# A change to a kernel

A Trainium2 kernel in raw Bass. Each change is traced through the code before it is run; then its result is given, and at the end why.

## The inputs

The reference program's inputs, by name, type and shape:

~~~text
x: float32 [16, 128, 256]
ctx_1024: float32 [16, 128, 256]
mask_1x1xSxS2_if1: int32 [1, 1, 128, 128]
mask_BxSxS2_fk0: float32 [16, 128, 128]
g_xattn: float32 [2]
g_ffn: float32 [2]
L0_xattn_Wq: float32 [256, 256]
L0_xattn_bq: float32 [256]
L0_xattn_Wk: float32 [256, 256]
L0_xattn_bk: float32 [256]
L0_xattn_Wv: float32 [256, 256]
L0_xattn_bv: float32 [256]
L0_xattn_Wo: float32 [256, 256]
L0_xattn_bo: float32 [256]
L0_ffn_Wg: float32 [8, 256, 256]
L0_ffn_Wu: float32 [8, 256, 256]
L0_ffn_Wd: float32 [8, 256, 256]
L0_ffn_Wr: float32 [256, 8]
L0_ffn_temperature: float32 [1]
L1_xattn_Wq: float32 [256, 256]
L1_xattn_bq: float32 [256]
L1_xattn_Wk: float32 [256, 256]
L1_xattn_bk: float32 [256]
L1_xattn_Wv: float32 [256, 256]
L1_xattn_bv: float32 [256]
L1_ffn_wg: float32 [256, 8]
L1_ffn_w1: float32 [8, 256, 1024]
L1_ffn_w2: float32 [8, 1024, 256]
~~~

## The kernel

This version passes the check below. Parts that the changes do not touch are left out, as marked.

~~~python
import math
from contextlib import ExitStack
import numpy as np
import concourse.bass as bass
from concourse import mybir
ALU = mybir.AluOpType
ACT = mybir.ActivationFunctionType
AX = mybir.AxisListType
F32 = mybir.dt.float32
F32R = mybir.dt.float32r
BF16 = mybir.dt.bfloat16
I32 = mybir.dt.int32
P = 128
B, S, D = 16, 128, 256
K2 = D // P
H, DH = 16, 16
T = B * S
GB = 4
G = B // GB
GT = GB * S
UNITS = 2 * B
E = 8
# ... lines 23 to 26 left out
NH = B // 2
PARTS = 4
# ... lines 29 to 31 left out
ROW = D + 4
# ... lines 33 to 40 left out
C_ID, C_TRI, C_ODD, C_IDX, C_REV, C_TOK, C_OWN, C_END = 0, 128, 256, 257, 257 + 128, 257 + 256, 257 + 272, 257 + 288
# ... lines 42 to 56 left out
        self.sem, self.per = sem, per
# ... lines 58 to 68 left out
        self.last = 0
# ... lines 70 to 73 left out
def block_kernel(nc, x, ctxT, maskf, mask0, gx, gf, wa0, bcols, bv0, bo0, w0, wrs, temp, wa1, bv1,
                 w1, w2, const, out, slots, kept):
    with ExitStack() as ctx:
        def sem(name):
            return ctx.enter_context(nc.semaphore(name))
        def sb(name, cols, dt=F32):
            return ctx.enter_context(nc.sbuf_tensor(name, [P, cols], dt))
        psum = ctx.enter_context(nc.psum_tensor("psum", [P, 8, 512], F32))
        ps = psum
        MX, ST, TL, GA, UP, DN = 0, 2, 4, 5, 6, 7
        x_all = sb("x_all", B * ROW).rearrange("p (t c) -> p t c", c=ROW)
        cst = sb("cst", C_N)
        ident = cst[:, C_ID:C_ID + P]
        neg_ident = sb("neg_ident", P)
        parity = sb("parity", 2)
        ones_r = sb("ones_r", P, F32R)
# ... lines 90 to 98 left out
        wr_raw = sb("wr_raw", 2 * K2 * E).rearrange("p (l k n) -> p l k n", l=2, k=K2)
# ... lines 100 to 122 left out
        wr = [w.rearrange("p (l k n) -> p l k n", l=2, k=K2) for w in pair(2 * K2 * P)]
# ... lines 124 to 142 left out
        def fcut(cols):
            wat[0] += cols
            assert wat[0] <= WORK, wat
            return work[:, wat[0] - cols:wat[0]]
# ... lines 147 to 185 left out
        p1T = fcut(GT).rearrange("p (b q) -> p b q", b=GB)
        lg1T = fcut(GT)
# ... lines 188 to 194 stand in the diff
        xn_a = [fcut(D) for _ in range(GB)]
        stB = fcut(6 * GB).rearrange("p (n s) -> p n s", s=6)
# ... lines 197 to 202 left out
        raw4 = [fcut(4096).rearrange("p (a n) -> p a n", a=2) for _ in range(2)]
        xd = [fcut(D) for _ in range(2)]
# ... lines 205 to 209 left out
        def reciprocal_root(dve, step, var, r, t):
            step(dve.tensor_scalar(t, var, EPS, None, ALU.add))
            step(dve.tensor_scalar(r.bitcast(I32), t.bitcast(I32), -0.5, float(0x5f3759df), ALU.mult, ALU.add))
            for _ in range(3):
                step(dve.tensor_tensor(u := scratch[:, 0:r.shape[1]], r, r, ALU.mult))
                step(dve.scalar_tensor_tensor(u, u, -0.5, t, ALU.mult, ALU.mult))
                step(dve.scalar_tensor_tensor(r, u, 1.5, r, ALU.add, ALU.mult))
        def alone(eng):
            eng.sem_inc(s_passed, 1)
        s_mask0 = sem("mask0_loaded")
        s_const, s_small, s_bias = sem("const_loaded"), sem("small_loaded"), sem("column_biases_loaded")
# ... lines 221 to 223 left out
        s_setup = Steps(sem("vector_setup_step"), 0)
        s_wa_hi, s_wa_lo = sem("attn_weights_high"), sem("attn_weights_low")
# ... lines 226 to 231 stand in the diff
        k_hi, k_lo, k_m = sem("k_high"), sem("k_low"), sem("k_masked")
        v_ok = sem("v_ready")
# ... lines 234 to 240 left out
        vs = Steps(sem("vector_step"), 0)
# ... lines 242 to 253 left out
        def signal(name, per):
            sg[name] = Signal(sem(name), per)
# ... lines 256 to 268 stand in the diff
        s1, s1m, m1 = sem("scores1_ready"), sem("scores1_masked"), sem("max1_ready")
        e1 = sem("probs1_ready")
        t1, p1_ok = sem("probs1_transposed"), sem("probs1T_ready")
        a1 = sem("attn1_ready")
        x3 = sem("x3_ready")
        l1, l1c, l1t = sem("logits1_ready"), sem("logits1_copied"), sem("logits1_transposed")
        ex1, r1e = sem("gate_shift_ready"), sem("gate_exp_ready")
        oh1, loc1, dest = sem("onehot_ready"), sem("places_ready"), sem("rows_ready")
        s_xs = [sem(f"{n}_slots_loaded") for n in ("first", "second", "other")]
        s_raw4 = [sem(f"expert1_weights_loaded{i}") for i in range(2)]
        w4_hi, w4_l1, w4_l2 = signal("expert1_high", 4), signal("expert1_w1_low", 2), signal("expert1_w2_low", 2)
# ... lines 280 to 305 left out
        def routed_at(b):
            return b // GB - 1 if b % GB == 0 and 0 < b // GB <= G else None
        def norm_at(b):
            if routed_at(b) is not None:
                h = b // 2 + 2
            elif b % 2 and routed_at(b - 1) is None:
# ... lines 312 to 315 left out
        def runs(n):
            return 0 <= n < NF
# ... lines 318 to 324 stand in the diff
                sp.dma_start(c_half[h % 2], ctxT[:, h * HT:(h + 1) * HT].rearrange("(k p) t -> p k t", p=P)
                             ).then_inc(s_c[h % 2], 16)
            def weights(m):
                sp.dma_start(wa0_raw[:, m, :, :], wa0[m].rearrange("(k p) n -> p k n", p=P)).then_inc(s_waraw[m], 16)
            def x_load(i, a, z):
                sp.dma_start(x_all[:, a:z, 0:D], x[a:z].rearrange("b s d -> s b d")).then_inc(s_x[i], 16)
# ... lines 331 to 344 left out
            for i, b in enumerate((bv0, bo0, bv1)):
                sp.dma_start(biasr[:, i * D:(i + 1) * D], b.rearrange("(a d) -> a d", a=1).to_broadcast([P, D])
                             ).then_inc(s_small, 16)
            sp.dma_start(wr_raw, wrs.rearrange("l (k p) e -> p l k e", p=P)).then_inc(s_small, 16)
            for a, i, n in ((gx, 0, 2), (gf, 2, 2), (temp, 4, 1)):
                sp.dma_start(scal[:, i:i + n], a.rearrange("(a d) -> a d", a=1).to_broadcast([P, n])
                             ).then_inc(s_small, 16)
# ... lines 352 to 386 left out
            def base_out(g):
                sp.wait_ge(x3, GB * g + GB)
# ... lines 389 to 451 left out
        def _(act):
# ... lines 453 to 524 left out
            def normalise_a(g):
                act.wait_ge(sa, g + 1)
                if g:
                    act.wait_ge(nat, GB * g)
                else:
                    act.wait_ge(x1t, B)
                for t in range(g * GB, (g + 1) * GB):
                    act.activation(xn_a[t % GB], x_all[:, t, 0:D], ACT.Identity, bias=shiftA[:, t:t + 1], scale=rstdA[:, t:t + 1]
                                   ).then_inc(na, 1)
            def ctx3_high(g):
                act.wait_ge(s_c3, g * 16 + 16)
                if g:
                    act.wait_ge(pk3, 2 * g)
                    act.wait_ge(pv3, 2 * g)
                act.activation(cT[0], c_in, ACT.Copy).then_inc(c3_hi, 1)
# ... lines 540 to 576 left out
            def logits_copy(g):
# ... lines 578 to 580 left out
                act.activation(lgT[0:E, :], ps[0:E, MX, :], ACT.Copy).then_inc(lgc, 1)
            for b in range(GB, STEPS):
                fa, fb = experts_of(b)
                nxt = (b + 1) // 2 + 1
                ahead, group, chosen = nxt < NH, routed_at(b), routed_at(b - 1)
# ... lines 586 to 630 left out
                if group is not None:
                    sigmoid_exp(group)
            w4_hi.credit(act)
            def split(g, i, a):
                act.wait_ge(s_raw4[i], 32 * g + 32)
                if not isinstance(g, int) or (g, i) != (0, 0):
                    act.wait_ge(d4.sem, d4.before(g, i + 1))
                act.activation(w4[i][0][:, a, :], raw4[i][:, a, :], ACT.Copy).then_inc(w4_hi.sem, 1)
            def xa_high(g):
                for c in range(2):
                    act.wait_ge(nat, GB * g + 2 * c + 2)
# ... lines 642 to 654 stand in the diff
                    if g:
                        act.wait_ge(a1, 2 * g)
                    act.activation(v1[:, 2 * c:2 * c + 2, :], ps[:, 2 + c, :].rearrange("p (b n) -> p b n", b=2), ACT.Copy
                                   ).then_inc(v1_ok, 1)
            def k1_evict(g):
                for m in range(2):
                    act.wait_ge(pk3, 2 * g + m + 1)
                    if g:
                        act.wait_ge(s1, g)
                    act.activation(k1[:, m, :], ps[:, m, :], ACT.Identity, bias=biasc[:, 6 + m:7 + m]).then_inc(k1_ok, 1)
            def q1_evict(g):
                for m in range(2):
                    act.wait_ge(pq3, 2 * g + m + 1)
                    act.activation(q1[:, m, :], ps[:, m, :], ACT.Identity, bias=bq1s[:, m:m + 1], scale=1.0 / 16
                                   ).then_inc(q1_ok, 1)
            def exponentials1(g):
                act.wait_ge(m1, g + 1)
                if g:
                    act.wait_ge(x3, GB * g)
                for b in range(GB):
                    act.activation(sc1[:, b, :], sc1[:, b, :], ACT.Exp, bias=nmax[:, b:b + 1], accum_out=sum1[:, b:b + 1]
                                   ).then_inc(e1, 1)
            def probs_copy(g):
                act.wait_ge(t1, g + 1)
                if g:
                    act.wait_ge(a1, 2 * g)
                act.activation(p1T, ps[:, 4, :].rearrange("p (b q) -> p b q", b=GB), ACT.Copy).then_inc(p1_ok, 1)
            def xb_high(g):
                for c in range(2):
                    act.wait_ge(nbt, GB * g + 2 * c + 2)
                    if g:
                        act.wait_ge(l1, g)
                    act.activation(two_seqs(xnT_b[0], c), in_bank(mix_banks(g) + c), ACT.Copy).then_inc(nb_hi, 1)
            def logits1_copy(g):
                act.wait_ge(l1, g + 1)
                if g:
                    act.wait_ge(l1t, g)
                act.activation(lg1T[0:E, :], ps[0:E, gate_bank(g), :], ACT.Copy).then_inc(l1c, 1)
            def gate_exp(g):
                act.wait_ge(ex1, g + 1)
                act.activation(r3[3], r3[2], ACT.Exp).then_inc(r1e, 1)
# ... lines 696 to 713 left out
            exponentials1(0)
            silu(28, 0)
            xa_high(1)
            h_high(28, 0)
            probs_copy(0)
            silu(28, 1)
            ctx3_high(1)
            h_high(28, 1)
            silu(29, 0)
            h_high(29, 0)
# ... lines 724 to 730 stand in the diff
            silu(30, 1)
            logits1_copy(0)
            h_high(30, 1)
            k1_evict(1)
            silu(31, 0)
            gate_exp(0)
            h_high(31, 0)
            q1_evict(1)
            silu(31, 1)
            normalise_a(2)
# ... lines 741 to 775 stand in the diff
                act.wait_ge(xd_t.sem, xd_t.now(g, i + 1))
                act.wait_ge(h1.sem, h1.before(g, 8 * i + 8))
# ... lines 778 to 790 left out
            def turn(g, last):
                for i in range(2):
                    nxt = (g, 1) if i == 0 else (g + 1, 0)
                    more = i == 0 or not last
# ... lines 795 to 809 left out
        def _(dve):
            su = s_setup
            def step(ins):
                dve.wait_ge(vs.sem, vs.done(ins))
            def weights_low(n):
                m = ORDER0[n]
                dve.wait_ge(s_wa_hi, n + 1)
                dve.tensor_tensor(wa[1][:, m, :, :], wa0_raw[:, m, :, :], wa[0][:, m, :, :], ALU.subtract).then_inc(s_wa_lo, 1)
# ... lines 818 to 840 left out
            def small_ready():
# ... lines 842 to 845 left out
                dve.wait_ge(su.sem, su.last)
# ... lines 847 to 849 left out
            def moments0(h):
# ... lines 851 to 853 left out
                dve.wait_ge(vs.sem, vs.last)
# ... lines 855 to 908 left out
            def o_low(b):
                dve.wait_ge(oT_hi, b + 1)
                dve.tensor_tensor(oT[1], front(TL), oT[0], ALU.subtract).then_inc(oT_lo, 1)
# ... lines 912 to 914 left out
            def add_residual(b):
# ... lines 916 to 918 left out
                dve.scalar_tensor_tensor(xo, ps[:, TL, 256:512], tgate[:, 0:1], xo, ALU.mult, ALU.add).then_inc(x1, 1)
# ... lines 920 to 934 left out
            def x1_low(b):
                dve.wait_ge(x1_hi, b + 1)
                sel = slice(b % GB * P, (b % GB + 1) * P)
                dve.tensor_tensor(xnF[b // GB % 2][1][:, :, sel], front(x1_bank(b)), xnF[b // GB % 2][0][:, :, sel],
                                  ALU.subtract).then_inc(x1_lo, 1)
# ... lines 940 to 944 left out
            def h_low(n, m):
                i = 2 * n + m
                dve.wait_ge(hh, i + 1)
                dve.tensor_tensor(hT[n % 2][1][:, m, :], gu[i % 2], hT[n % 2][0][:, m, :], ALU.subtract).then_inc(hl, 1)
            def accumulate(n, half):
# ... lines 950 to 955 left out
                for j in range(2):
                    t = 2 * half + j
                    ins = dve.scalar_tensor_tensor(x_all[:, g * GB + t, 0:D], ps[:, DN, j * D:(j + 1) * D],
# ... lines 959 to 965 left out
            def over_e(col):
                return col.rearrange("p (t o) -> p t o", o=1).to_broadcast([P, GB, E])
# ... lines 968 to 975 left out
            def routing_z(g):
                dve.wait_ge(lgt, g + 1)
# ... lines 978 to 983 stand in the diff
                seq(dve.scalar_tensor_tensor(rt[6], rt[1], 0.0, rt[6], ALU.is_le, ALU.mult))
                dve.wait_ge(r_inh, g + 1)
                seq(dve.tensor_scalar(rt[2], rt[2], 1.0, None, ALU.add))
                seq(dve.reciprocal(rt[2], rt[2]))
                seq(dve.tensor_scalar(rt[2], rt[2], -GOLD, None, ALU.add))
                dve.scalar_tensor_tensor(rt[3], rt[2], -1.0, rt[2], ALU.mult, ALU.max).then_inc(r_dist, 1)
            def zones(g):
                dve.wait_ge(r_in, g + 1)
                seq(dve.tensor_tensor(rt[4], rt[4], rt[6], ALU.mult))
                seq(dve.tensor_reduce(rs[0], r[4], AX.X, ALU.add))
# ... lines 994 to 1010 left out
            def stats_a(g, col):
                dve.wait_ge(ac, 2 * E * (g + 1))
                for b in range(GB):
                    vs.done(dve.bn_stats(stA[:, col + b, :], x_all[:, g * GB + b, 0:D]))
            def moments_a(g, col):
                dve.wait_ge(vs.sem, vs.last)
                for b in range(GB):
                    vs.done(dve.bn_aggr(mvA[:, g * GB + b, :], stA[:, col + b, :]))
                dve.wait_ge(vs.sem, vs.last)
            def root_a(first, groups):
                sel = slice(first * GB, (first + groups) * GB)
                reciprocal_root(dve, step, mvA[:, sel, 1:2].rearrange("p n o -> p (n o)"), rstdA[:, sel],
                                newtonA[:, 0:groups * GB])
                dve.scalar_tensor_tensor(shiftA[:, sel], mvA[:, sel, 0:1].rearrange("p n o -> p (n o)"), -1.0, rstdA[:, sel],
                                         ALU.mult, ALU.mult).then_inc(sa, groups)
# ... lines 1026 to 1036 left out
            dve.wait_ge(su.sem, su.last)
# ... lines 1038 to 1042 left out
            dve.wait_ge(s_small, 16 * 7)
# ... lines 1044 to 1073 left out
            for b in range(GB, STEPS):
                fa, fb = experts_of(b)
                nxt = (b + 1) // 2 + 1
                ahead, group, chosen = nxt < NH, routed_at(b), routed_at(b - 1)
# ... lines 1078 to 1140 left out
                    else:
                        q_low(nxt, TL)
                if runs(fb):
# ... lines 1144 to 1149 stand in the diff
                    else:
                        v_add(nxt, TL)
                if runs(fb):
                    h_low(fb, 1)
                if group is not None:
                    distance(group)
                if runs(fb - 1):
                    accumulate(fb - 1, 1)
            def xa_low(g):
                for c in range(2):
                    dve.wait_ge(na_hi, 2 * g + c + 1)
                    dve.tensor_tensor(two_seqs(xnT[1], c), in_bank(2 + c), two_seqs(xnT[0], c), ALU.subtract
                                      ).then_inc(na_lo, 1)
            def mask_and_max(g):
# ... lines 1164 to 1174 left out
            def attention_gates(g):
                dve.wait_ge(e1, GB * g + GB)
                step(dve.reciprocal(gsc, sum1))
                step(dve.tensor_scalar(gsc, gsc, tgate[:, 1:2], None, ALU.mult))
            def add_attention(g):
                for b in range(GB):
                    dve.wait_ge(a1, 2 * g + b // 2 + 1)
                    dve.wait_ge(xv, g * GB + b + 1)
                    xo = x_all[:, g * GB + b, 0:D]
                    dve.scalar_tensor_tensor(xo, ps[:, mix_banks(g) + b // 2, (b % 2) * D:(b % 2 + 1) * D], gsc[:, b:b + 1],
                                             xo, ALU.mult, ALU.add).then_inc(x3, 1)
            def moments_b(g):
                dve.wait_ge(x3, GB * g + GB)
                for b in range(GB):
                    vs.done(dve.bn_stats(stB[:, b, :], x_all[:, g * GB + b, 0:D]))
                dve.wait_ge(vs.sem, vs.last)
                for b in range(GB):
                    vs.done(dve.bn_aggr(mvB[:, b, :], stB[:, b, :]))
                dve.wait_ge(vs.sem, vs.last)
            def root_b(g):
                sel = slice(g * GB, (g + 1) * GB)
                r = x_all[:, sel, D:D + 1].rearrange("p n o -> p (n o)")
                reciprocal_root(dve, step, mvB[:, :, 1:2].rearrange("p n o -> p (n o)"), r, newtonB)
                dve.scalar_tensor_tensor(x_all[:, sel, D + 1:D + 2], mvB[:, :, 0:1], -1.0, x_all[:, sel, D:D + 1],
                                         ALU.mult, ALU.mult).then_inc(sb_ok, 1)
            def xb_low(g):
                for c in range(2):
                    dve.wait_ge(nb_hi, 2 * g + c + 1)
                    dve.tensor_tensor(two_seqs(xnT_b[1], c), in_bank(mix_banks(g) + c), two_seqs(xnT_b[0], c), ALU.subtract
                                      ).then_inc(nb_lo, 1)
            top, rank, gate, row, place = (r3s[i] for i in range(5))
            def over8(col):
                return col.rearrange("p (t o) -> p t o", o=1).to_broadcast([P, GB, E])
            def pick_expert(g):
                lp = ps[:, gate_bank(g), 0:GB * E].rearrange("p (b e) -> p b e", e=E)
                dve.wait_ge(l1t, g + 1)
                step(dve.tensor_reduce(top, lp, AX.X, ALU.max))
                step(dve.tensor_tensor(r3[0], lp, over8(top), ALU.is_equal))
                step(dve.tensor_tensor(r3[0], r3[0], cst[:, C_REV:C_REV + GB * E].rearrange("p (b e) -> p b e", e=E), ALU.mult))
# ... lines 1214 to 1222 stand in the diff
                dve.wait_ge(r1e, g + 1)
                step(dve.tensor_reduce(gate, r3[3], AX.X, ALU.add))
                step(dve.reciprocal(gate, gate))
                step(dve.tensor_scalar(x_all[:, g * GB:(g + 1) * GB, D + 2:D + 3], gate.rearrange("p (b o) -> p b o", o=1),
                                       tgate[:, 3:4], None, ALU.mult))
            def pick_place(g):
                dve.wait_ge(loc1, g + 1)
                step(dve.tensor_tensor(r3[1], ps[:, gate_bank(g), GB * E:2 * GB * E].rearrange("p (b e) -> p b e", e=E),
                                       oh_b[:, :, :], ALU.mult))
                step(dve.tensor_reduce(place, r3[1], AX.X, ALU.add))
                step(dve.tensor_tensor(row, row, place, ALU.add))
                step(dve.scalar_tensor_tensor(row, place, float(CAP), row, ALU.is_lt, ALU.mult))
                dve.tensor_tensor(tok_idx[:, g * GB:(g + 1) * GB], row, cst[:, C_OWN + g * GB:C_OWN + (g + 1) * GB], ALU.add
                                  ).then_inc(dest, 1)
# ... lines 1237 to 1293 left out
            slot_and_gate(0)
            h_mult(31, 1)
            pick_place(0)
# ... lines 1297 to 1299 left out
            accumulate(31, 1)
            mask_and_max(1)
# ... lines 1302 to 1335 stand in the diff
                                      ).then_inc(xd_ok.sem, 1)
            def slots_low(g, i):
                dve.wait_ge(di_hi.sem, di_hi.now(g, i + 1))
                dve.tensor_tensor(slot_cols(diT[i][1]), in_bank(6 + i), slot_cols(diT[i][0]), ALU.subtract
                                  ).then_inc(di_lo.sem, 1)
            def split_w2(g, i):
                dve.wait_ge(w4_hi.sem, w4_hi.now(g, 2 * i + 2))
                dve.tensor_tensor(w4[i][1][:, 1, :], raw4[i][:, 1, :], w4[i][0][:, 1, :], ALU.subtract).then_inc(w4_l2.sem, 1)
            def hidden_low(g, i, f):
                dve.wait_ge(h1_hi.sem, h1_hi.now(g, 8 * i + f + 1))
                dve.scalar_tensor_tensor(h4[i][1][:, f, :], ps[:, f % 4, 0:CAP], 0.0, h4[i][0][:, f, :], ALU.max, ALU.subtract
                                         ).then_inc(h1_lo.sem, 1)
            def rows_out(g, i, last):
# ... lines 1349 to 1356 left out
                for j in range(2):
# ... lines 1358 to 1360 left out
                    ins = dve.scalar_tensor_tensor(yo[i][j], ps[:, 4 if last and j else 4 + i, j * D:(j + 1) * D], row[:, D + 2:D + 3],
                                                   row[:, 0:D], ALU.mult, ALU.add)
                    ins.then_inc(y4.sem if j else ds4.sem, 1)
            def turn(g, last):
                for i in range(2):
                    nxt = (g, 1) if i == 0 else (g + 1, 0)
                    more = i == 0 or not last
                    for f in range(8):
                        hidden_low(g, i, f)
                    if more:
                        slots_low(*nxt)
                        split_w2(*nxt)
                    rows_out(g, i, last and i == 1)
# ... lines 1374 to 1379 stand in the diff
        @block.tensor
        def _(pe):
            THREE = ((0, 0), (0, 1), (1, 0))
            def product(dst, left, right, last_of=None):
                n = 0
                for k in range(K2):
                    for i, j in THREE:
                        mm = pe.matmul(dst, left(i, k), right(j, k), start=(n == 0), stop=(n == 3 * K2 - 1))
                        n += 1
                return mm
# ... lines 1390 to 1395 left out
            def v_project(h, bank):
                pe.wait_ge(c_lo, h + 1)
                for s in range(2):
                    mm = product(ps[:, bank, s * D:(s + 1) * D], lambda i, k: cH[h % 2][i][:, k, s * P:(s + 1) * P],
                                 lambda j, k: wa[j][:, 2, k, :])
                mm.then_inc(pj_v, 1)
            def xn_transpose(h, bank):
                pe.wait_ge(ln0, 2 * h + 2)
                for s in range(2):
                    for k in range(K2):
                        mm = pe.transpose(ps[:, bank, s * 256 + k * P:s * 256 + (k + 1) * P], xn0[s][:, k * P:(k + 1) * P], ident)
                mm.then_inc(xt_tr, 1)
# ... lines 1408 to 1412 left out
            def hide_for_max(u):
                if u:
# ... lines 1415 to 1420 stand in the diff
            def hide_shifted(u):
                if u:
                    pe.wait_ge(ex, u)
                for j in range(2):
                    pe.matmul(ps[:, ST + j, :], ident_b[:, :], hide[:, 1:2, :].to_broadcast([P, 4, P]), start=True, stop=False,
                              skip_group_check=True)
            def scores_for_max(u):
# ... lines 1428 to 1432 left out
                for m in range(2):
                    for j in range(2):
                        r = 32 * (2 * gp + j)
                        mm = pe.matmul(ps[:, MX + j, m * 256:(m + 1) * 256], qT[h % 2][r:r + 32, m, t:t + P],
                                       kM[h % 2][r:r + 32, m, :, t:t + P], start=False, stop=True, skip_group_check=True)
                mm.then_inc(sc_q, 1)
# ... lines 1439 to 1451 left out
            def shift(u):
                pe.wait_ge(dg, u + 1)
                for j in range(2):
                    mm = pe.matmul(ps[:, ST + j, :], ones_r[:, :], diag[:, 4 * j:4 * j + 4, :],
                                   start=False, stop=True, skip_group_check=True)
                mm.then_inc(sc_k, 1)
# ... lines 1458 to 1465 left out
            def values(b):
# ... lines 1467 to 1477 left out
                for gp in range(2):
                    for j in range(2):
                        c = 2 * gp + j
                        for s in range(4):
                            head = (s // 2) * 8 + c * 2 + s % 2
                            mm = pe.matmul(ps[32 * s:32 * s + 32, TL, c * P:(c + 1) * P], v0[h % 2][:, b % 2, head, :],
                                           probs[gp][:, 4 * j + s, :], start=True, stop=True, skip_group_check=True)
                mm.then_inc(pv, 1)
            def o_transpose(b):
                pe.wait_ge(o_raw, b + 1)
                for c in range(4):
                    mm = pe.transpose(ps[:, TL, c * P:(c + 1) * P], oT_raw[:, c, :], ident)
                mm.then_inc(o_tr, 1)
            def o_back(b):
                pe.wait_ge(o_n, b + 1)
                for k in range(K2):
                    mm = pe.transpose(ps[:, TL, k * P:(k + 1) * P], o_tok[:, k * P:(k + 1) * P], ident)
                mm.then_inc(o_nt, 1)
# ... lines 1496 to 1498 left out
            def x1_transpose(b):
# ... lines 1500 to 1502 left out
                for k in range(K2):
                    mm = pe.transpose(ps[:, x1_bank(b), k * P:(k + 1) * P], xn1[:, k * P:(k + 1) * P], ident)
                mm.then_inc(x1t, 1)
# ... lines 1506 to 1522 left out
            def down(n, half):
# ... lines 1524 to 1531 left out
                for j in range(2):
                    t = 2 * half + j
                    mm = product(ps[:, DN, j * D:(j + 1) * D], lambda a, k: hT[n % 2][a][:, k, t * P:(t + 1) * P],
                                 lambda c, k: w2s[n % 2][c][:, GU + k * D:GU + (k + 1) * D])
                mm.then_inc(dn, 1)
# ... lines 1537 to 1544 stand in the diff
            pe.wait_ge(s_wa_lo, 1)
            k_project(0, GA)
            pe.wait_ge(s_const, 16)
# ... lines 1548 to 1593 left out
            for b in range(GB, STEPS):
# ... lines 1595 to 1622 left out
                group = routed_at(b)
# ... lines 1624 to 1659 left out
            def transposes3(g, xn3, bank, ready, done):
                for b in range(GB):
                    pe.wait_ge(ready, GB * g + b + 1)
                    for k in range(K2):
                        mm = pe.transpose(ps[:, bank + b // 2, (b % 2) * 256 + k * P:(b % 2) * 256 + (k + 1) * P],
                                          xn3[b][:, k * P:(k + 1) * P], ident)
                    mm.then_inc(done, 1)
            def k1_project(g):
                pe.wait_ge(c3_hi, g + 1)
                pe.wait_ge(c3_lo, g + 1)
                if g == 0:
                    pe.wait_ge(r_z, G)
# ... lines 1672 to 1680 left out
            def xa_transpose(g):
                if g:
                    pe.wait_ge(v1_ok, 2 * g)
                transposes3(g, xn_a, 2, na, nat)
            def v1_project(g):
                pe.wait_ge(c3_hi, g + 1)
                pe.wait_ge(c3_lo, g + 1)
                pe.wait_ge(na_hi, 2 * g + 2)
                pe.wait_ge(na_lo, 2 * g + 2)
                for c in range(2):
                    for i in range(2):
                        b = 2 * c + i
                        mm = product(ps[:, 2 + c, i * D:(i + 1) * D], lambda i, k: cT[i][:, k, b * P:(b + 1) * P],
                                     lambda j, k: wa[j][:, 2, k, :])
                    mm.then_inc(pv3, 1)
            def q1_project(g):
                pe.wait_ge(na_hi, 2 * g + 2)
                pe.wait_ge(na_lo, 2 * g + 2)
                pe.wait_ge(k1_ok, 2 * g + 2)
                for m in range(2):
                    product(ps[:, m, :], lambda i, k: wa[i][:, 0, k, m * P:(m + 1) * P], lambda j, k: xnT[j][:, k, :]
                            ).then_inc(pq3, 1)
            def scores1(g):
                pe.wait_ge(q1_ok, 2 * g + 2)
                if g == 1:
                    pe.wait_ge(dest, 1)
                elif g:
                    pe.wait_ge(p1_ok, g)
                for b in range(GB):
                    for k in range(2):
                        mm = pe.matmul(ps[:, 4, b * P:(b + 1) * P], q1[:, k, b * P:(b + 1) * P], k1[:, k, b * P:(b + 1) * P],
                                       start=(k == 0), stop=(k == 1))
                mm.then_inc(s1, 1)
            def probs_transpose(g):
                for b in range(GB):
                    pe.wait_ge(e1, GB * g + b + 1)
                    mm = pe.transpose(ps[:, 4, b * P:(b + 1) * P], sc1[:, b, :], ident)
                mm.then_inc(t1, 1)
            def attend(g):
# ... lines 1720 to 1724 left out
                for b in range(GB):
                    mm = pe.matmul(ps[:, mix_banks(g) + b // 2, (b % 2) * D:(b % 2 + 1) * D], p1T[:, b, :], v1[:, b, :],
                                   start=True, stop=True)
# ... lines 1728 to 1739 stand in the diff
                for b in range(GB):
                    mm = pe.transpose(ps[:, gate_bank(g), b * E:(b + 1) * E], lg1T[0:E, b * P:(b + 1) * P], ident[0:E, 0:E])
                mm.then_inc(l1t, 1)
            def places(g):
                pe.wait_ge(oh1, g + 1)
                place = ps[:, gate_bank(g), GB * E:2 * GB * E].rearrange("p (b e) -> p b e", e=E)
                pe.matmul(place, tri_b[:, :], oh_b[:, :, :], start=True, stop=False)
                for b in range(GB - 1):
                    pe.matmul(place[:, b + 1:GB, :], ones_b[:, :], oh_b[:, b:b + 1, :].to_broadcast([P, GB - 1 - b, E]),
                              start=False, stop=False, skip_group_check=True)
                pe.matmul(place, ones_b[:, :], ones_before[:, :].rearrange("p (o e) -> p o e", o=1).to_broadcast([P, GB, E]),
                          start=False, stop=True).then_inc(loc1, 1)
# ... lines 1752 to 1791 left out
            q1_project(1)
            gate_up(31, 1)
            down(30, 1)
            scores1(1)
# ... lines 1796 to 1799 left out
            pe.wait_ge(ac, 2 * NF)
            def keep_warm(n):
# ... lines 1802 to 1839 stand in the diff
                pe.wait_ge(xd_ok.sem, xd_ok.now(g, 2 * i + 2))
                pe.wait_ge(di_lo.sem, di_lo.before(g, i + 1))
                for j in range(2):
                    for k in range(K2):
                        mm = pe.transpose(ps[:, 6 + i, j * 256 + k * P:j * 256 + (k + 1) * P], xd[j][:, k * P:(k + 1) * P], ident)
                mm.then_inc(xd_t.sem, 1)
            def hidden(g, i, f):
                n = 8 * i + f
                if f == 0:
# ... lines 1849 to 1851 left out
                    pe.wait_ge(w4_l1.sem, w4_l1.now(g, i + 1))
# ... lines 1853 to 1855 left out
            def down4(g, i, last):
                pe.wait_ge(w4_hi.sem, w4_hi.now(g, 2 * i + 2))
                pe.wait_ge(w4_l2.sem, w4_l2.now(g, i + 1))
# ... lines 1859 to 1861 left out
                for j in range(2):
                    bank = 4 if last and j else 4 + i
                    for f in range(8):
                        if j == 0:
                            pe.wait_ge(h1_lo.sem, h1_lo.now(g, 8 * i + f + 1))
                        for n, (a, b) in enumerate(THREE):
                            mm = pe.matmul(ps[:, bank, j * D:(j + 1) * D], h4[i][a][:, f, j * P:(j + 1) * P],
                                           w4[i][b][:, 1, f * D:(f + 1) * D], start=(f == 0 and n == 0), stop=(f == 7 and n == 2))
                    if last and j == 0:
                        mm.then_inc(d4_first, 1)
                mm.then_inc(d4.sem, 1)
# ... lines 1873 to 1884 left out
        def _(pool):
            for s in (w4_l1, out_left):
                s.credit(pool)
            def ctx0_low(h):
                pool.wait_ge(c_hi, h + 1)
                pool.tensor_tensor(cH[h % 2][1], c_half[h % 2], cH[h % 2][0], ALU.subtract).then_inc(c_lo, 1)
# ... lines 1891 to 1905 left out
            def split_parts(n, a, z, high, low):
                i, step = n % 2, (z - a) // PARTS
                for c in range(a, z, step):
                    pool.tensor_copy(w2s[i][0][:, c:c + step], raw[i][:, c:c + step]).then_inc(high, 1)
# ... lines 1910 to 1924 left out
            def router_ready():
                pool.wait_ge(s_small, 16 * 7)
# ... lines 1927 to 1935 stand in the diff
            ctx0_low(0)
            pool.wait_ge(s_const, 16)
# ... lines 1938 to 1942 left out
            for b in range(STEPS):
# ... lines 1944 to 1962 left out
                if b == 2:
                    pool.wait_ge(s_fill, 1)
                    pool.dma_start(slots[0:T, :].rearrange("(t p) c -> p t c", p=P),
                                   fill[:, :].rearrange("p (o c) -> p o c", o=1).to_broadcast([P, T // P, ROW])
                                   ).then_inc(s_disp, 16)
# ... lines 1968 to 1982 left out
            pool.tensor_tensor(wa[1][:, 0:3, :, :], wa1_raw, wa[0][:, 0:3, :, :], ALU.subtract).then_inc(s_wa1_lo, 1)
            def split_w1(g, i):
                pool.wait_ge(w4_hi.sem, w4_hi.now(g, 2 * i + 1))
                pool.tensor_tensor(w4[i][1][:, 0, :], raw4[i][:, 0, :], w4[i][0][:, 0, :], ALU.subtract).then_inc(w4_l1.sem, 1)
            def ctx_low(g):
                pool.wait_ge(c3_hi, g + 1)
                pool.tensor_tensor(cT[1], c_in, cT[0], ALU.subtract).then_inc(c3_lo, 1)
            def dispatch(g):
                pool.wait_ge(dest, g + 1)
                for t in range(g * GB, g * GB + GB):
                    pool.indirect_dma_start(out=slots[:, :], out_offset=bass.IndirectOffsetOnAxis(ap=tok_idx[:, t:t + 1], axis=0),
                                            in_=x_all[:, t, :], in_offset=None).then_inc(s_disp, 16)
            def value_bias(g):
                pool.wait_ge(s_bo, 2)
                for t in range(g * GB, (g + 1) * GB):
                    pool.wait_ge(na, t + 1)
                    pool.tensor_tensor(x_all[:, t, 0:D], x_all[:, t, 0:D], bv1r, ALU.add).then_inc(xv, 1)
            ctx_low(0)
            value_bias(0)
            value_bias(1)
            ctx_low(1)
            value_bias(2)
# ... lines 2005 to 2015 stand in the diff
                for j, rows in enumerate((ds4, y4)):
                    pool.wait_ge(rows.sem, rows.now(g, i + 1))
                    alone(pool)
# ... lines 2019 to 2022 left out
            def rows_have_left(g, i):
                pool.wait_ge(s_sc[i], 32 * g + 32)
                alone(pool)
                pool.sem_inc(out_left.sem, 1)
# ... lines 2027 to 2071 left out
~~~

## The check

Each version is built for the chip and then run in the instruction-level simulator with its race detector on. The run must end, and the outputs must be finite and agree with the reference within bounds. A version can fail by a data race, a semaphore race, a deadlock, NaN or inf, wrong values, a read of memory that it has not written, or a refusal by the build. The simulator fills memory that was never written with NaN and refuses most reads of bytes that still belong to an earlier tile. The race detector takes semaphore waits and drains, with what follows from them, as order. Queue order serves between TensorE's matmuls and transposes, except in the row-tile case below; on another engine it does not order a compute instruction's write after an earlier compute instruction's read, whatever the distance. It also counts as data races, when nothing orders them, two engines on one PSUM bank and 32-partition quadrant, reads included; two matmuls from different row tiles of one tiling mode into one bank and quadrant; and two Pool instructions in which different Q7 cores both read or both write the same 16 partitions, the cores being counted from each operand's start partition. A wait on an engine's compute instruction covers its earlier compute instructions. Most reads of SBUF or PSUM bytes last written under another tensor's name are refused, padding included.

## Change 1, to the kernel above

~~~diff
--- before.py
+++ after.py
@@ -188,7 +188,6 @@
         r3 = [fcut(GB * E).rearrange("p (b e) -> p b e", b=GB) for _ in range(4)]
         r3s = [fcut(GB) for _ in range(5)]
         counted = fcut(E)
-        xn_b = [fcut(D) for _ in range(GB)]
         nmax, sum1, gsc = fcut(GB), fcut(GB), fcut(GB)
         assert wat[0] <= fmark + 4096
         wat[0] = fmark + 4096
@@ -226,6 +225,7 @@
         s_bo = sem("bias_gated")
         s_tanh, s_fill, s_wr = sem("tanh_ready"), sem("fill_ready"), sem("router_weights_split")
         s_wr0 = sem("router_weights_high")
+        s_wsum, s_wc = sem("router_weights_summed"), sem("second_router_weights_step")
         c_hi, c_lo = sem("ctx_high"), sem("ctx_low")
         ln0, xt_tr, xt_hi, xt_lo = sem("xn_ready"), sem("xn_transposed"), sem("xnT_high"), sem("xnT_low")
         pj_k, pj_v, pj_q = sem("k_projected"), sem("v_projected"), sem("q_projected")
@@ -256,13 +256,13 @@
             return sg[name]
         s_c3, s_m3, s_wa1, s_base = sem("ctx3_loaded"), sem("mask_loaded"), sem("wa1_loaded"), sem("base_out_written")
         s_wa1_hi, s_wa1_lo = sem("wa1_high"), sem("wa1_low")
-        s_disp = sem("rows_dispatched")
+        s_disp, s_sent = sem("rows_dispatched"), sem("last_rows_sent")
         c3_hi, c3_lo = sem("ctx3_high"), sem("ctx3_low")
         sa, sb_ok = sem("xn2_scale_ready"), sem("xn3_scale_ready")
         xv = sem("x_with_value_bias")
         na, nat = sem("xn2_ready"), sem("xn2_transposed")
         na_hi, na_lo = sem("xn2T_high"), sem("xn2T_low")
-        nb, nbt = sem("xn3_ready"), sem("xn3_transposed")
+        nbt = sem("x3_transposed")
         nb_hi, nb_lo = sem("xn3T_high"), sem("xn3T_low")
         pk3, pv3, pq3 = sem("k1_projected"), sem("v1_projected"), sem("q1_projected")
         k1_ok, v1_ok, q1_ok = sem("k1_ready"), sem("v1_ready"), sem("q1_ready")
@@ -318,7 +318,7 @@
         def mix_banks(g):
             return 0 if g == 0 else 6
         def gate_bank(g):
-            return 4 if g == 0 else 5
+            return (4, 5, 5, 1)[g]
         @block.sync
         def _(sp):
             def ctx0_load(h):
@@ -642,13 +642,6 @@
                     if g:
                         act.wait_ge(pq3, 2 * g)
                     act.activation(two_seqs(xnT[0], c), in_bank(2 + c), ACT.Copy).then_inc(na_hi, 1)
-            def normalise_b(g):
-                act.wait_ge(sb_ok, g + 1)
-                if g:
-                    act.wait_ge(nbt, GB * g)
-                for t in range(g * GB, (g + 1) * GB):
-                    act.activation(xn_b[t % GB], x_all[:, t, 0:D], ACT.Identity, bias=x_all[:, t, D + 1:D + 2],
-                                   scale=x_all[:, t, D:D + 1]).then_inc(nb, 1)
             def v1_evict(g):
                 for c in range(2):
                     act.wait_ge(pv3, 2 * g + c + 1)
@@ -724,7 +717,6 @@
             silu(29, 1)
             v1_evict(1)
             h_high(29, 1)
-            normalise_b(0)
             xb_high(0)
             silu(30, 0)
             h_high(30, 0)
@@ -741,35 +733,33 @@
             h_high(31, 1)
             ctx3_high(2)
             exponentials1(1)
-            def turn3(ga, gb):
-                more = ga is not None and ga + 1 < G
-                probs_copy(gb)
-                if ga is None:
-                    act.wait_ge(a1, 2 * G)
-                    split(0, 0, 0)
-                    split(0, 0, 1)
-                else:
-                    q1_evict(ga)
-                    if more:
-                        normalise_a(ga + 1)
-                    v1_evict(ga)
-                normalise_b(gb)
-                xb_high(gb)
-                if more:
-                    ctx3_high(ga + 1)
-                logits1_copy(gb)
-                if ga is not None:
-                    exponentials1(ga)
-                gate_exp(gb)
-                if more:
-                    xa_high(ga + 1)
-                if more:
-                    k1_evict(ga + 1)
             xa_high(2)
             k1_evict(2)
-            turn3(2, 1)
-            turn3(3, 2)
-            turn3(None, 3)
+            probs_copy(1)
+            q1_evict(2)
+            xb_high(1)
+            normalise_a(3)
+            v1_evict(2)
+            ctx3_high(3)
+            exponentials1(2)
+            logits1_copy(1)
+            probs_copy(2)
+            xa_high(3)
+            gate_exp(1)
+            k1_evict(3)
+            q1_evict(3)
+            xb_high(2)
+            exponentials1(3)
+            v1_evict(3)
+            logits1_copy(2)
+            probs_copy(3)
+            gate_exp(2)
+            xb_high(3)
+            logits1_copy(3)
+            gate_exp(3)
+            act.wait_ge(a1, 2 * G)
+            split(0, 0, 0)
+            split(0, 0, 1)
             for s in (di_hi, h1_hi):
                 s.credit(act)
             def slots_high(g, i):
@@ -978,6 +968,14 @@
                 if g:
                     dve.wait_ge(s_wexp, g)
                 dve.tensor_scalar(rt[1], ps[:, MX + 1, 0:GB * E], scal[:, 5:6], -80.0, ALU.mult, ALU.max).then_inc(r_z, 1)
+            def router_centred():
+                dve.wait_ge(s_wsum, 1)
+                sums = ps[:, MX + 1, 64:64 + E].rearrange("p (o e) -> p o e", o=1).to_broadcast([P, K2, E])
+                dve.scalar_tensor_tensor(wr_raw[:, 1, :, :], sums, -1.0 / D, wr_raw[:, 1, :, :], ALU.mult, ALU.add).then_inc(s_wc, 1)
+                dve.wait_ge(s_wc, 1)
+                dve.tensor_copy(wr[0][:, 1, :, 0:E], wr_raw[:, 1, :, :]).then_inc(s_wc, 1)
+                dve.wait_ge(s_wc, 2)
+                dve.tensor_tensor(wr[1][:, 1, :, 0:E], wr_raw[:, 1, :, :], wr[0][:, 1, :, 0:E], ALU.subtract).then_inc(s_wc, 1)
             def distance(g):
                 dve.wait_ge(r_z, g + 1)
                 seq(dve.tensor_scalar(rt[6], rt[1], Z_LO, None, ALU.is_ge))
@@ -1144,6 +1142,8 @@
                     h_mult(fb, 1)
                 if group is not None:
                     routing_z(group)
+                if group == 0:
+                    router_centred()
                 if ahead:
                     if b % 2:
                         xn_low(nxt, TL)
@@ -1214,9 +1214,11 @@
                 step(dve.tensor_reduce(rank, r3[0], AX.X, ALU.max))
                 if g:
                     dve.wait_ge(loc1, g)
-                dve.tensor_tensor(r3[2], lp, over8(top), ALU.subtract).then_inc(ex1, 1)
-                dve.wait_ge(ex1, g + 1)
                 dve.tensor_tensor(oh_b[:, :, :], r3[0], over8(rank), ALU.is_equal).then_inc(oh1, 1)
+                step(dve.tensor_tensor(r3[2], lp, over8(top), ALU.subtract))
+                dve.wait_ge(sb_ok, g + 1)
+                dve.tensor_tensor(r3[2], r3[2], x_all[:, g * GB:(g + 1) * GB, D:D + 1].to_broadcast([P, GB, E]), ALU.mult
+                                  ).then_inc(ex1, 1)
             def slot_and_gate(g):
                 dve.wait_ge(oh1, g + 1)
                 step(dve.scalar_tensor_tensor(row, rank, -float(CAP), cst[:, C_END + g * GB:C_END + (g + 1) * GB], ALU.mult, ALU.add))
@@ -1302,34 +1304,41 @@
             def first_split(a, done):
                 dve.wait_ge(w4_hi.sem, w4_hi.now(0, a + 1))
                 dve.tensor_tensor(w4[0][1][:, a, :], raw4[0][:, a, :], w4[0][0][:, a, :], ALU.subtract).then_inc(done, 1)
-            def turn3(ga, gb):
-                more = ga is not None and ga + 1 < G
-                if more:
-                    stats_a(ga + 1, 0)
-                    moments_a(ga + 1, 0)
-                    root_a(ga + 1, 1)
-                attention_gates(gb)
-                add_attention(gb)
-                moments_b(gb)
-                root_b(gb)
-                if ga is not None:
-                    mask_and_max(ga)
-                xb_low(gb)
-                if ga is None:
-                    first_split(0, w4_l1.sem)
-                pick_expert(gb)
-                slot_and_gate(gb)
-                pick_place(gb)
-                if more:
-                    xa_low(ga + 1)
             xa_low(2)
-            turn3(2, 1)
-            turn3(3, 2)
-            turn3(None, 3)
+            stats_a(3, 0)
+            moments_a(3, 0)
+            root_a(3, 1)
+            attention_gates(1)
+            add_attention(1)
+            moments_b(1)
+            xb_low(1)
+            mask_and_max(2)
+            root_b(1)
+            xa_low(3)
+            pick_expert(1)
+            slot_and_gate(1)
+            pick_place(1)
+            attention_gates(2)
+            add_attention(2)
+            moments_b(2)
+            xb_low(2)
+            mask_and_max(3)
+            root_b(2)
+            pick_expert(2)
+            attention_gates(3)
+            add_attention(3)
+            slot_and_gate(2)
+            pick_place(2)
+            moments_b(3)
+            xb_low(3)
+            root_b(3)
+            pick_expert(3)
+            slot_and_gate(3)
+            pick_place(3)
             for s in (xd_ok, di_lo, w4_l2, h1_lo, y4, ds4, idx4):
                 s.credit(dve)
-            dve.wait_ge(s_disp, 16 * B + 16)
-            first_split(1, w4_l2.sem)
+            dve.wait_ge(s_sent, 1)
+            first_split(0, w4_l1.sem)
             def first_slots_norm():
                 for j in range(2):
                     dve.tensor_scalar(xd[j], xs[:, j, 0:D], xs[:, j, D:D + 1], xs[:, j, D + 1:D + 2], ALU.mult, ALU.add
@@ -1374,6 +1383,7 @@
             dve.wait_ge(s_xs[0], 16)
             first_slots_norm()
             slots_low(0, 0)
+            first_split(1, w4_l2.sem)
             with dve.Fori(0, E // 2 - 1) as g:
                 turn(g, False)
             turn(E // 2 - 1, True)
@@ -1415,6 +1425,7 @@
                     pe.wait_ge(mx_ok, u)
                 if u % 8 == 3 and u > 8:
                     pe.wait_ge(r_z, u // 8)
+                    pe.wait_ge(s_wc, 1)
                 for j in range(2):
                     pe.matmul(ps[:, MX + j, :], ident_b[:, :], hide[:, 0:1, :].to_broadcast([P, 4, P]), start=True, stop=False,
                               skip_group_check=True)
@@ -1537,8 +1548,16 @@
             def logits0(g):
                 pe.wait_ge(mx_ok, min(UNITS, 2 * GB * (g + 1) + 3))
                 product(ps[:, MX, :], lambda i, k: wr[i][:, 0, k, :], lambda j, k: xnF[g % 2][j][:, k, :]).then_inc(lg, 1)
+            def router_sums():
+                pe.wait_ge(s_small, 16 * 7)
+                for c in range(K2):
+                    mm = pe.matmul(ps[:, MX + 1, 64:64 + E], ones_r[:, :].bitcast(F32), wr_raw[:, 1, c, :], start=(c == 0),
+                                   stop=(c == K2 - 1))
+                mm.then_inc(s_wsum, 1)
             def logits0_transpose(g):
                 pe.wait_ge(lgc, g + 1)
+                if g == 0:
+                    router_sums()
                 for t in range(GB):
                     mm = pe.transpose(ps[:, MX + 1, t * E:(t + 1) * E], lgT[0:E, t * P:(t + 1) * P], ident[0:E, 0:E])
                 mm.then_inc(lgt, 1)
@@ -1728,12 +1747,14 @@
                     if b % 2:
                         mm.then_inc(a1, 1)
             def xb_transpose(g):
-                transposes3(g, xn_b, mix_banks(g), nb, nbt)
+                transposes3(g, [x_all[:, g * GB + b, 0:D] for b in range(GB)], mix_banks(g), x3, nbt)
             def logits1(g):
                 pe.wait_ge(nb_hi, 2 * g + 2)
                 pe.wait_ge(nb_lo, 2 * g + 2)
-                if g > 1:
-                    pe.wait_ge(dest, g)
+                if g == 0:
+                    pe.wait_ge(s_wc, 3)
+                if g == 2:
+                    pe.wait_ge(dest, 2)
                 product(ps[:, gate_bank(g), :], lambda i, k: wr[i][:, 1, k, :], lambda j, k: xnT_b[j][:, k, :]).then_inc(l1, 1)
             def logits1_transpose(g):
                 pe.wait_ge(l1c, g + 1)
@@ -1802,38 +1823,39 @@
                 for _ in range(n):
                     pe.matmul(ps[:, 0, :], ident_b[:, :], hide[:, 0:1, :].to_broadcast([P, 4, P]), start=True, stop=True,
                               skip_group_check=True)
-            def turn3(ga, gb):
-                more, last = ga is not None and ga + 1 < G, ga is None
-                probs_transpose(gb)
-                if last:
-                    keep_warm(2)
-                attend(gb)
-                if last:
-                    keep_warm(22)
-                else:
-                    q1_project(ga)
-                    v1_project(ga)
-                    scores1(ga)
-                xb_transpose(gb)
-                if more:
-                    xa_transpose(ga + 1)
-                else:
-                    keep_warm(5)
-                logits1(gb)
-                if not more:
-                    keep_warm(2)
-                logits1_transpose(gb)
-                if more:
-                    k1_project(ga + 1)
-                else:
-                    keep_warm(4)
-                places(gb)
             xa_transpose(2)
             k1_project(2)
-            turn3(2, 1)
-            turn3(3, 2)
-            turn3(None, 3)
-            keep_warm(44)
+            probs_transpose(1)
+            attend(1)
+            q1_project(2)
+            xb_transpose(1)
+            v1_project(2)
+            scores1(2)
+            logits1(1)
+            xa_transpose(3)
+            probs_transpose(2)
+            logits1_transpose(1)
+            k1_project(3)
+            attend(2)
+            places(1)
+            q1_project(3)
+            xb_transpose(2)
+            scores1(3)
+            v1_project(3)
+            logits1(2)
+            probs_transpose(3)
+            logits1_transpose(2)
+            keep_warm(2)
+            attend(3)
+            places(2)
+            xb_transpose(3)
+            keep_warm(8)
+            logits1(3)
+            keep_warm(2)
+            logits1_transpose(3)
+            keep_warm(6)
+            places(3)
+            keep_warm(48)
             for s in (xd_t, h1, d4):
                 s.credit(pe)
             def slots_transposed(g, i):
@@ -1927,9 +1949,9 @@
                 for i in range(2):
                     pool.memset(wr[i].bitcast(F32), 0.0).then_inc(s_wr0, 1)
                 pool.wait_ge(s_wr0, 2)
-                pool.tensor_copy(wr[0][:, :, :, 0:E], wr_raw).then_inc(s_wr0, 1)
+                pool.tensor_copy(wr[0][:, 0, :, 0:E], wr_raw[:, 0, :, :]).then_inc(s_wr0, 1)
                 pool.wait_ge(s_wr0, 3)
-                pool.tensor_tensor(wr[1][:, :, :, 0:E], wr_raw, wr[0][:, :, :, 0:E], ALU.subtract).then_inc(s_wr, 1)
+                pool.tensor_tensor(wr[1][:, 0, :, 0:E], wr_raw[:, 0, :, :], wr[0][:, 0, :, 0:E], ALU.subtract).then_inc(s_wr, 1)
             def x_with_bias(b):
                 pool.wait_ge(ln0, b + 1)
                 pool.tensor_tensor(x_all[:, b, 0:D], x_all[:, b, 0:D], bo0r, ALU.add).then_inc(xb_ok, 1)
@@ -2005,11 +2027,13 @@
             pool.wait_ge(s_disp, 16)
             ctx_low(2)
             dispatch(0)
+            ctx_low(3)
             value_bias(3)
-            ctx_low(3)
             dispatch(1)
             dispatch(2)
             dispatch(3)
+            alone(pool)
+            pool.sem_inc(s_sent, 1)
             def scatter(g, i):
                 pool.wait_ge(idx4.sem, idx4.now(g, i + 1))
                 alone(pool)
~~~

### Trace

1. The hunks in order.
 - `xn_b` is cut from the work area, and new semaphores `s_wsum`, `s_wc` and `s_sent` appear. `nb` goes.
 - `nbt` is kept. `gate_bank` becomes (4, 5, 5, 1).
 - `normalise_b` and its calls go. The ACT, DVE and PE `turn3` loops are unrolled into new orders.
 - `router_centred` (DVE) and `router_sums` (PE, bank MX+1 = 1, columns 64:72) are added. `hide_for_max` gains a wait on `s_wc`.
 - `pick_expert` raises `oh1` earlier, reads `lp` again for `r3[2]`, and scales by column D of `x_all`.
 - `xb_transpose` transposes raw `x_all` rows on `x3`. `logits1` waits on `s_wc` 3 for g = 0 and on `dest` 2 for g = 2.
 - Pool splits only half 0 of `wr`, swaps `ctx_low(3)` and `value_bias(3)`, and raises `s_sent`.

2. Space. Removing `xn_b` shrinks the section before `assert wat[0] <= fmark + 4096`, and `wat[0]` is then set to the same place. Later cuts do not move.

3. `router_sums`: operands. `ones_r[:, :].bitcast(F32)` is [128,128] fp32 and `wr_raw[:, 1, c, :]` is [128,8] fp32, accumulated for c = 0, 1. Both operands are fp32 in SBUF and the output is fp32 in PSUM. The result is the sum over all 256 rows on every partition. Multiplied by -1.0/D and added to `wr_raw`, it gives centred weights, so x·wc = (x − mean)·w. The missing rstd is applied in `pick_expert`. The arithmetic holds.

4. `router_centred`: legality and order. `scalar_tensor_tensor` takes one PSUM tensor and one SBUF tensor, which VectorE allows. DVE waits `s_wsum` 1, so the PE reads of `wr_raw` are finished before it writes them. Next it waits `s_wc` 1 and then 2 between its own dependent steps. `wr[0]` and `wr[1]` were memset by Pool. DVE has waited `lgt` 1, which follows `logits0(0)` reading `wr`. The PE wait on `s_wr` is in left-out lines, so that link is unseen. No claim rests on it.

5. Can PE overwrite bank MX+1 while DVE reads the sums? After group 0, `hide_for_max(11)` waits `r_z` 1 and now `s_wc` 1. The sums are read by the instruction that raises `s_wc` to 1. PE raises `s_wsum` before reaching u = 11, so there is no cycle. That access is closed by `pe.wait_ge(s_wc, 1)`.

6. `xb_transpose(g)`: `transposes3(g, [x_all[...]], mix_banks(g), x3, nbt)`. For each b, PE waits `x3 >= 4g+b+1`, then writes `ps[:, bank + b // 2, (b % 2) * 256 ...]`. The bank is `mix_banks(g) + b // 2`, the same bank that `add_attention(g)` reads.
 - g = 0: banks 0 and 1. g = 1 to 3: banks 6 and 7.
 - `add_attention` b = 0 reads bank mix, columns 0:256, and raises `x3` to 4g+1.
 - DVE then does b = 1: it waits `a1` and `xv`, and reads bank mix, columns 256:512.
 - PE for b = 0 needs only `x3 >= 4g+1`, then transposes into bank mix, columns 0:256.
 Question: does anything put the DVE read for b = 1 before that PE write? Try g = 3. PE runs `attend(3)`, `places(2)`, `xb_transpose(3)`. `places(2)` waits `oh1` 3, raised in `pick_expert(2)`, which stands before `attention_gates(3)` and `add_attention(3)` on DVE. It covers none of those reads. The columns differ, but the bank and all four quadrants are shared. The Trainium skill's PSUM page says a TensorE write beside a VectorE read on one bank and quadrant collides even at disjoint columns.
 For g = 1, PE has `attend(1)`, `q1_project(2)`, `xb_transpose(1)`. `q1_project(2)` waits `na_hi`, `na_lo` and `k1_ok`, and `xa_low(2)` precedes `add_attention(1)` on DVE. Nothing there covers b = 1 either. The second pair (b = 2 write, b = 3 read) repeats this in the next bank. The old path waited `nb`, from `normalise_b` after `sb_ok`, which came after all four additions; those waits went with the removed block. This is an unordered pair.

7. `pick_expert` against `places`. DVE now issues `oh_b ... .then_inc(oh1, 1)` and only afterwards `step(dve.tensor_tensor(r3[2], lp, over8(top), ALU.subtract))`, where `lp` is in `gate_bank(g)`, columns 0:32. PE's `places(g)` waits `oh1, g + 1` and writes `gate_bank(g)`, columns 32:64. For g = 3, PE has `logits1_transpose(3)`, `keep_warm(6)`, `places(3)`. The warm matmuls carry no wait, so the matmul into bank 1 and the DVE read of bank 1 are unordered. For g = 1, `k1_project(3)` and `attend(2)` stand between. ACT's `probs_copy(2)`, needed by that attention, precedes `gate_exp(1)`, so no printed wait covers the late read. Formerly the `lp` subtract came before `oh1`. A second unordered pair stands here.

8. Bank 1 for g = 3. `q1_evict(3)` reads bank 1, and `scores1(3)` waits `q1_ok` 8 before `logits1(3)`. In the expert phase `hidden` f = 0 waits `w4_l1.now(0, 1)`, raised by `first_split(0, ...)` after `pick_place(3)` on DVE. The warm matmuls write bank 0, whose last reader `q1_evict` m = 0 is covered by the same `q1_ok` wait.

9. Gate bank 5 for g = 2. `logits1(2)` waits `dest` 2, which follows `pick_place(1)`'s read of bank 5. `pick_place(1)` needs `loc1` 2 from `places(1)`, which PE issues earlier. For `logits1(2)`, no cycle and no conflict.

10. Deadlock walk of the new orders.
 - `probs_transpose(2)` needs `e1` 12, hence `m1` 3, hence `mask_and_max(2)` after `xb_low(1)`. PE has already issued `xb_transpose(1)` and `scores1(2)`.
 - `logits1_transpose(1)` needs `l1c` 2, and ACT reaches it after `exponentials1(2)`.
 - `attend(3)` needs `probs_copy(3)`, which needs `probs_transpose(3)`; `places(2)` follows it. DVE's `add_attention(3)` precedes `slot_and_gate(2)`, which needs `r1e` 3 from `gate_exp(2)`. ACT reaches that after `probs_copy(3)`.
 - `sb_ok` is raised by `root_b(g)` before `pick_expert(g)` in each printed turn.
 - `s_sent` follows `dispatch(3)`, which waits `dest` 4.
 The printed order moves forward.

11. Weighing. The centring arithmetic and the unrolled orders hold on the printed lines. Two PSUM bank conflicts do not depend on unseen lines: `xb_transpose` released one sequence at a time against `add_attention`'s next read (step 6), and the late `lp` read against `places` (step 7). The first is met earlier in each turn, possibly already for group 0. A detector that works from waits should report a data race before the outputs are compared.

Verdict before the run: it fails with a data race (chance of passing: 4 in 100).

### Result

The version failed with a data race.

~~~text
PsumBankConflict: PSUM bank conflict (core 0): PE WRITE(psum) and the earlier DVE READ(psum) both use PSUM bank 4, partitions 0-31, and nothing orders them: the earlier instruction is DVE instruction #976 and engine PE is only synchronized with DVE instructions through #975.
Prior Instruction I-3693 : DVE TensorTensor out=[dt.float32@work_set+6720:[[11712, 128], [1, 32]]] in=[dt.float32@psum_set+2048:[[4096, 128], [1, 32]], dt.float32@work_set+6784:[[11712, 128], [1, 4], [0, 8]]] op=AluOpType.subtract  update:S[vector_step]++1
Current Instruction I-8172 :  PE Matmult wait:S[onehot_ready]>=1 out=[dt.float32@psum_set+2080:[[4096, 128], [1, 32]]] in=[dt.bfloat16@oh_b_set:[[32, 128], [1, 32]], dt.bfloat16@tri_b_set:[[128, 128], [1, 128]]] start_tensor_calc=True stop_tensor_calc=False tile_size=(128, 128) tile_position=(0, 0) 
~~~

## Trying a fix

Step 7 found it, here for `places(0)`: PE instruction I-8172 waits `onehot_ready` 1, which covers DVE through #975, while the `lp` subtract is #976, on bank 4. That subtract must precede `oh1`. Step 6's pair also stands, so `xb_transpose` needs all four `x3` increments.

~~~diff
--- before.py
+++ after.py
@@ -1215,6 +1215,6 @@
                 if g:
                     dve.wait_ge(loc1, g)
+                step(dve.tensor_tensor(r3[2], lp, over8(top), ALU.subtract))
                 dve.tensor_tensor(oh_b[:, :, :], r3[0], over8(rank), ALU.is_equal).then_inc(oh1, 1)
-                step(dve.tensor_tensor(r3[2], lp, over8(top), ALU.subtract))
                 dve.wait_ge(sb_ok, g + 1)
                 dve.tensor_tensor(r3[2], r3[2], x_all[:, g * GB:(g + 1) * GB, D:D + 1].to_broadcast([P, GB, E]), ALU.mult
@@ -1748,4 +1748,5 @@
                         mm.then_inc(a1, 1)
             def xb_transpose(g):
+                pe.wait_ge(x3, GB * g + GB)
                 transposes3(g, [x_all[:, g * GB + b, 0:D] for b in range(GB)], mix_banks(g), x3, nbt)
             def logits1(g):
~~~

The `oh1` wait now covers every `lp` read, and the `x3` wait covers all four reads by `add_attention(g)` before either mix bank is written. Those additions need only `a1` and `xv`, raised by earlier PE work and Pool, so no cycle is visible. Counts and space stay the same. What remains is a hidden second fault in later groups, in the expert phase after `s_sent`, or in left-out lines. Passing looks more likely than not. Chance of passing: 77 in 100.

The patched version passed the check.

The run confirms the cure of the reported pair; it tested the two hunks together, so the second is not proven alone, and the patched version was not run on a chip. The first hunk puts the `lp` subtract back ahead of `oh1`, as before the change. The second orders more than the rule asks: "needs all four `x3` increments" is false, since a bank needs only its own two, and the added wait holds the first bank's transposes until the second bank's reads are done. "Those additions need only `a1` and `xv`" is incomplete: they also read `gsc`, which `attention_gates` computes after its `e1` wait. `probs_transpose(g)` waits for the same `e1` count earlier on PE, so that adds no cycle.

## Why change 1 failed

The deciding rule is in the check: two engines on one PSUM bank and quadrant need order, and a wait on an engine's compute instruction covers it and its earlier compute instructions, not later ones. The Trainium skill's PSUM page agrees and measured PSUM_COLLISION, with wrong read data, even at disjoint columns. Before the change the subtract came ahead of `oh_b`, so `oh1` covered it. On a chip the two would collide if they overlapped in time; neither version was run on one.

The trace in hindsight. The verdict before the run was right. Step 7 decided it, though it worked g = 3 and g = 1 and the run stopped in group 0.

Step 11 ranks the other pair first: "The first is met earlier in each turn, possibly already for group 0". The run reported group 0's `places` conflict first. The group 0 remark was a guess, since that PE order is left out. Step 7's g = 1 claim leans on `attend` and `k1_project`, whose waits are left out in whole or in part; its g = 3 case stands on printed lines.

Step 6's pair was not reported. The printed waits leave it open for g = 1 and g = 3, and the patched version closes it, so no run shows it alone. The pass also settles, for the simulator, steps 3 and 10 on arithmetic and deadlock.

To carry over. When a semaphore increment is moved ahead of another instruction, or a wait is replaced by a finer one, list that engine's reads and writes of each PSUM bank and quadrant that another engine also uses. Check that each is ordered before or after the other engine's access, even where the columns differ; one meant to come before must be covered by the increment that the other engine waits on.
